# A change to a kernel

A Trainium2 kernel in raw Bass. Each change is traced through the code before it is run; then its result is given, and at the end why.

## The inputs

From the reference program:

~~~python
kernel_name = 'mk_macaron_d1_jaxref_r8_e3f896'
~~~

The reference program's inputs, by name, type and shape:

~~~text
L0_attn_x: float32 [1, 2048, 128]
L0_attn_wq: float32 [128, 128]
L0_attn_bq: float32 [128]
L0_attn_wk: float32 [128, 128]
L0_attn_bk: float32 [128]
L0_attn_wv: float32 [128, 128]
L0_attn_bv: float32 [128]
L0_attn_wo: float32 [128, 128]
L0_attn_bo: float32 [128]
L0_ffn_W_fc: float32 [512, 128]
L0_ffn_ln_w: float32 [512]
L0_ffn_ln_b: float32 [512]
L0_ffn_W_proj: float32 [128, 512]
~~~

## The kernel

This version passes the check below. Parts that the changes do not touch are left out, as marked.

~~~python
from contextlib import ExitStack
import numpy as np
import concourse.bass as bass
from concourse import mybir
F32 = mybir.dt.float32
BF16 = mybir.dt.bfloat16
ALU = mybir.AluOpType
ACT = mybir.ActivationFunctionType
AX = mybir.AxisListType
P = 128
S = 2048
D = 128
H = 512
NH = 16
HD = D // NH
NT = S // P
CT = 4
NC = NT // CT
CS = CT * P
KH = H // P
LN_EPS = 1e-5
ABS_EPS = 1e-6
Q_PART = (0, 1, 0, 1, 2, 0)
K_PART = (0, 1, 1, 0, 0, 2)
HR = 64
R_QK = len(Q_PART) * HD
R_ALL = R_QK + 3
# ... lines 28 to 58 stand in the diff
SETUP_V = 9
W_DMAS = 11
C_TILE = CT
C_TWO = 2
C_EXP = 3
C_ONE = 1
C_RING = PRING // BATCH
def rope_tables():
# ... lines 67 to 69 left out
    sin = np.concatenate([-np.sin(ang), np.sin(ang)], 1)
    both = np.stack([cos, sin], 0).astype(np.float32)
# ... lines 72 to 77 stand in the diff
        def sem(name):
            return ctx.enter_context(nc.semaphore(name))
        ps = ctx.enter_context(nc.psum_tensor("ps", [P, 8, 512], F32))
        psb = ps[:, :, :].bitcast(BF16)
        FC, TP = 0, 7
        PR = (6, 4)
        TR = (4, 5, 6)
        A0, EXP, PO = 0, (4, 5, 7), 6
# ... lines 86 to 92 stand in the diff
        hid = ring[:, 0:KH, :]
        sq = ring[:, KH:2 * KH, :]
        sqsum = ring[:, 2 * KH:3 * KH - 1, :]
        XT = ring[:, 3 * KH - 1, :]
        xn = sb("xn", [P, CT, D])
        st = sb("st", [P, NT, 6])
        mv = sb("mv", [P, NT, 2])
# ... lines 100 to 107 left out
        ident = sb("ident", [P, P])
        identb = sb("identb", [P, P], BF16)
        ones = sb("ones", [P, P])
# ... lines 111 to 124 left out
        lnb = sb("lnb", [P, KH])
        lnbB = sb("lnbB", [P, KH, P])
        halfb = sb("halfb", [P, D])
        w_n = sb("w_n", [P, 4, D])
        WT = sb("WT", [P, 4, D])
# ... lines 130 to 133 left out
        qs = X[:, 2 * CT:4 * CT, :].rearrange("p (n t) d -> p n t d", n=2)
        terms = sb("terms", [P, 2, CT, NH, HR], BF16)
# ... lines 136 to 144 stand in the diff
        cuts = sb("cuts", [P, 2, 2 * CT])
# ... lines 146 to 156 stand in the diff
        ident0 = sem("ident0")
        consts = sem("consts")
# ... lines 159 to 167 left out
        h_ready = sem("h_ready")
        sq_ready = sem("sq_ready")
# ... lines 170 to 173 left out
        x1_ready = sem("x1_ready")
# ... lines 175 to 179 left out
        terms_k = sem("terms_k")
        terms_q = sem("terms_q")
# ... lines 182 to 189 stand in the diff
        p_ready = sem("p_ready")
        pv_done = sem("pv_done")
        po_free = sem("po_free")
        m_step = sem("m_step")
# ... lines 194 to 208 stand in the diff
        def _(sp):
# ... lines 210 to 230 stand in the diff
        def _(pool):
            g = nc.gpsimd
            for free, credit in ((xt_done, C_ONE), (xt_ready, C_ONE), (h_ready, C_TILE), (pr_ready, C_ONE),
                                 (sq_ready, C_ONE), (hid_used, C_ONE),
                                 (x1_ready, C_TWO), (qk_ev, C_TILE), (terms_k, C_ONE), (terms_q, C_ONE),
                                 (t_done, TURNS), (t_ev, C_EXP), (p_ready, C_EXP), (pv_done, C_RING),
                                 (po_free, C_ONE)):
# ... lines 238 to 255 stand in the diff
            g.memset(eps[:, :], LN_EPS)
            g.memset(WpC[:, :, D:D + 1], 1.0)
            g.memset(ones[:, :], 1.0).then_inc(consts, 1)
            pool.wait_ge(consts, 1)
            def ln_scale(which, c, b):
                n = c + NC * which + 1
                pool.wait_ge(ln_mv, n)
                t = slice(b * CT, (b + 1) * CT)
                g.tensor_tensor(ve[:, t], mv[:, t, 1], eps[:, :], ALU.add).then_inc(ln_ve, 1)
                pool.wait_ge(ln_ve, n)
                g.tensor_tensor(rs[:, t], ve[:, t], half_neg[:, :], ALU.pow).then_inc(ln_rs, 1)
# ... lines 267 to 282 stand in the diff
            pool.wait_ge(v_set, 1)
            g.memset(Vx[:, :, 0:NH * VW].rearrange("p t (h n) -> p t h n", n=VW)[:, :, :, HD:VW], 1.0)
# ... lines 285 to 291 stand in the diff
                    ln_scale(1, c + 1, 0)
# ... lines 293 to 303 left out
                g.tensor_tensor(chunk(X2, c), chunk(X1, c),
                                biasB[:, 3, :].unsqueeze(1).broadcast_to([P, CT, D]), ALU.add).then_inc(xb_ready, 1)
            with pool.Fori(0, NC - 1) as c:
# ... lines 307 to 347 stand in the diff
            def rows_of(src, c, i):
                return src[:, bass.ds(c * CT + i, 1), :].rearrange("p t d -> p (t d)")
            def row_stats(src, c, b):
                for i in range(CT):
                    v.bn_stats(st[:, b * CT + i, :], rows_of(src, c, i))
                dve.drain()
                for i in range(CT):
                    last = v.bn_aggr(mv[:, b * CT + i, :], st[:, b * CT + i, :])
                last.then_inc(ln_mv, 1)
            def norm_rows(which, src, c, b):
# ... lines 358 to 367 stand in the diff
            def link(ins):
                chain[0] += 1
                ins.then_inc(setup_v, 1)
                dve.wait_ge(setup_v, chain[0])
# ... lines 372 to 392 left out
            norm_rows(0, X, 0, 0)
            dve.wait_ge(w_in, 16 * W_DMAS)
# ... lines 395 to 402 stand in the diff
            norm_rows(0, X, 2, 2)
# ... lines 404 to 411 left out
            def square(p, c, k):
                dve.wait_ge(h_ready, (c + p * NC) * KH + k + C_TILE + 1)
                v.tensor_tensor(sq[:, k, :], hid[:, k, :], hid[:, k, :], ALU.mult)
            def add_square(k):
                dve.drain()
                return v.tensor_tensor(sqsum[:, k - 1, :], sqsum[:, k - 2, :] if k > 1 else sq[:, 0, :],
                                       sq[:, k, :], ALU.add)
# ... lines 419 to 422 left out
            def variance(p, c, parity):
                o = results(parity)
                dve.wait_ge(pr_ready, c + p * NC + C_ONE + 1)
                v.tensor_scalar(by_bank(mean2[:, :]), o[:, :, :, D], 2.0 / H, None, ALU.mult)
                v.tensor_scalar(by_bank(var4[:, :]), o[:, :, :, D + 1], 4.0 / H, 4.0 * LN_EPS, ALU.mult, ALU.add)
                dve.drain()
                v.tensor_tensor(msq4[:, :], mean2[:, :], mean2[:, :], ALU.mult)
                dve.drain()
                v.tensor_tensor(var4[:, :], var4[:, :], msq4[:, :], ALU.subtract)
                dve.drain()
                v.tensor_scalar(var4[:, :], var4[:, :], 4.0 * LN_EPS, None, ALU.max).then_inc(h_var, 1)
            def update(p, c, parity):
                o = results(parity)
                dst = (X1, Y)[p]
                dve.wait_ge(xb_ready, c + 2 * p * NC + 1)
                dve.wait_ge(h_rs, c + p * NC + 1)
# ... lines 439 to 473 stand in the diff
                return t[:, n, :, :].rearrange("p t (h d) -> p (t h) d", d=HD)
            def term(n, r):
                return terms[:, n, :, :, :].rearrange("p t h r -> p (t h) r")[:, :, r * HD:(r + 1) * HD]
            def project_chunk(c, more):
# ... lines 478 to 490 left out
                done = [0]
# ... lines 492 to 528 left out
                dve.wait_ge(t_done, c * TURNS + TURNS)
# ... lines 530 to 533 left out
                assert (k0, k2, done[0]) == (*K_CUT, QSTEPS)
# ... lines 535 to 647 stand in the diff
            act.dma_start(lnw[:, :], ln_w.rearrange("(k p) -> p k", p=P), allow_slow_non_contiguous=True)\
# ... lines 649 to 651 left out
            for n, w in enumerate((wq, wk, wv, wo)):
                act.dma_start(w_n[:, n, :], w).then_inc(w_in, 16)
# ... lines 654 to 656 left out
            def take_xt(slot, c, to):
                act.wait_ge(xt_done, c + NC * slot + C_ONE + 1)
# ... lines 659 to 681 left out
            def project_chunk(c, more):
# ... lines 683 to 692 left out
                for m in range(TURNS):
                    to, e = (QT, KT)[m // 4], m % 4
                    act.wait_ge(t_done, c * TURNS + m + TURNS + 1)
                    a.copy(to[:, 2 * e:2 * e + 2, bass.ds(c * CS, CS)],
                           psb[:, TR[m % 3], :].rearrange("p (j n) -> p j n", j=2)).then_inc(t_ev, 1)
            take_xt(1, 0, XT)
# ... lines 699 to 729 stand in the diff
            t = nc.tensor
            def put_xt(slot, c):
                pe.wait_ge(xn_ready, c + NC * slot + 1)
                pe.wait_ge(xt_ready, c + NC * slot + C_ONE)
# ... lines 734 to 736 left out
            def expand_block(p, c, k):
                pe.wait_ge(h_ready, (c + p * NC) * KH + k + 1)
                t.matmul(ps[:, FC + k, :], WfcT[:, k * P:(k + 1) * P], XF[:, bass.ds(c * CS, CS)],
                         start=True, stop=True).then_inc(fc_ready, 1)
            def expand(p, c):
                for k in range(KH):
                    expand_block(p, c, k)
# ... lines 744 to 748 left out
            t.matmul(ps[:, TP, 0:2], ones[:, :], asum[:, :], start=True, stop=True).then_inc(setup_p, 1)
# ... lines 750 to 754 left out
            warm(WARM, TR[2])
            def other_weights():
# ... lines 757 to 763 stand in the diff
                    last = t.matmul(ps[:, TR[1], D:2 * D], ones[:, :], WpS[:, k, :], start=(k == 0),
                                    stop=(k == KH - 1))
                last.then_inc(setup_p, 1)
            put_xt(0, 0)
            pe.wait_ge(xt_ready, C_ONE + 1)
# ... lines 769 to 772 left out
            pe.wait_ge(xt_ready, C_ONE + 2)
            expand(0, 1)
            put_xt(0, 3)
            pe.wait_ge(xt_ready, NC + C_ONE)
            pe.wait_ge(setup_v, SETUP_V)
            def out_tile(i, parity):
                bank = PR[parity] + i // 2
# ... lines 780 to 786 stand in the diff
                                        start=(k == 0), stop=(k == KH - 1))
                last.then_inc(hid_used, 1)
            def sum_squares(p, c, parity):
                pe.wait_ge(sq_ready, c + p * NC + C_ONE + 1)
                for i in range(CT):
# ... lines 792 to 811 stand in the diff
                for i in range(CT):
                    pe.wait_ge(qk_ev, c * CT + i + 1)
                    t.matmul(ps[:, FC + i, 0:3 * D], XT[:, i * P:(i + 1) * P],
                             WT[:, 0:3, :].rearrange("p n d -> p (n d)"), start=True, stop=True).then_inc(qkv_ready, 1)
            def turn_terms(c, m):
                n, e = m // 4, m % 4
                if e == 0:
                    pe.wait_ge((terms_q, terms_k)[n], c + C_ONE + 1)
                pe.wait_ge(t_ev, c * TURNS + (C_EXP if m < 3 else m + 1))
# ... lines 821 to 828 left out
            pe.wait_ge(x1_ready, NC + C_TWO)
            with pe.Fori(0, NC - 1) as c:
                put_xt(1, c + 1)
# ... lines 832 to 925 stand in the diff
                    pe.wait_ge(qk_ev, NT + C_TILE)
# ... lines 927 to 968 stand in the diff
def kernel(**inputs):
# ... lines 970 to 985 left out
~~~

## The check

Each version is built for the chip and then run in the instruction-level simulator with its race detector on. The run must end, and the outputs must be finite and agree with the reference within bounds. A version can fail by a data race, a semaphore race, a deadlock, NaN or inf, wrong values, a read of memory that it has not written, or a refusal by the build. The simulator fills memory that was never written with NaN and refuses most reads of bytes that still belong to an earlier tile.

## Change 1, to the kernel above

~~~diff
--- before.py
+++ after.py
@@ -28,31 +28,25 @@
 PAIRS = NH // 2
 SCALE = float(1.0 / np.sqrt(np.float32(HD)))
 TURNS = 2 * PAIRS // 2
-VW = HD + 1
+VW = 2 * HD
 VCOLS = NH * VW + 32 - VW
 A_STEP = 2 * CT * 2
 B_STEP = 2 * NT
 BATCH = 4
 NB = B_STEP // BATCH
-LEAD = 23
+LEAD = 25
 PRING = 16
-SHARED_AT = 12
-SPLIT = 2 * SHARED_AT
-TOP_AT = 2 * A_STEP - LEAD
+NG = NC * PAIRS
+UNITS = NG * A_STEP
+CUT_AT = 2
+SUM_AT = 3
+REC_AT = 8
 OUT_AT = 4
-A_IT = PAIRS * A_STEP
-B_IT = PAIRS * B_STEP
-PV_IT = PAIRS * NB
-SLOT_IT = PAIRS * (A_STEP + 1)
-def unit_slot(n):
-    return n + max(0, (n - LEAD - SHARED_AT) // A_STEP + 2)
-def shared_slot(w, last=False):
-    units = LEAD + A_STEP * w + SHARED_AT
-    return (min(units, A_IT) if last else units) + w + 1
-TURN_ORDER = [("T", 0), ("T", 1), ("F", 0), ("T", 2), ("F", 1), ("F", 2), ("T", 3), ("F", 3)]
-TURNED = {x: n for n, x in enumerate(TURN_ORDER)}
-LATE = {(6, 5): ("T", 0), (6, 6): ("O", 0), (6, 7): ("T", 1), (7, 0): ("O", 1), (7, 1): ("F", 0),
-        (7, 2): ("T", 2), (7, 3): ("O", 2), (7, 5): ("F", 1), (7, 7): ("F", 2)}
+ROW_DMAS = 4
+OD_DMAS = 8
+LATE = {(NG - 2, 5): ("O", 0), (NG - 2, 6): ("O", 1), (NG - 2, 7): ("O", 2),
+        (NG - 1, 1): ("F", 0), (NG - 1, 3): ("F", 1), (NG - 1, 5): ("F", 2)}
+LAST_COL = 2 * (D + 2) + 4
 QSTEPS = 12
 K_CUT = (9, 12)
 WARM = 10
@@ -72,6 +66,7 @@
     return np.ascontiguousarray(both.reshape(2, NT, P, HD).transpose(2, 0, 1, 3))
 def macaron(nc, x, wq, bq, wk, bk, wv, bv, wo, bo, w_fc, ln_w, ln_b, w_proj, out):
     rope_dram = nc.inline_tensor(rope_tables(), name="rope_tables").ap()
+    sums = nc.dram_tensor("head_sums", [NG, P, CS], F32, kind="Internal").ap()
     with ExitStack() as ctx:
         def sb(name, shape, dt=F32):
             return ctx.enter_context(nc.sbuf_tensor(name, shape, dt))
@@ -86,7 +81,6 @@
         X = sb("X", [P, NT, D])
         X1 = sb("X1", [P, NT, D])
         X2 = sb("X2", [P, NT, D])
-        AO = X
         Y = X1
         XB = sb("XB", [P, NT, D])
         ring = sb("ring", [P, PRING, CS])
@@ -136,9 +130,10 @@
         KT = sb("KT", [P, PAIRS, S], BF16)
         QT = sb("QT", [P, PAIRS, S], BF16)
         XF = QT[:, 0:2, :].rearrange("p j n -> p (j n)").bitcast(F32)
-        XO = QT[:, 2, 0:2 * CS].bitcast(F32).rearrange("p (i d) -> p i d", d=D)
-        XOT = QT[:, 3, 0:2 * CS].bitcast(F32)
-        QS = sb("QS", [P, PAIRS, CS], BF16)
+        OT = X[:, :, :].rearrange("p t d -> p (t d)")
+        late_rows = terms[:, :, :, :, :].rearrange("p n t h r -> p (n t h r)").bitcast(F32)
+        OD = late_rows[:, 0:4 * CS].rearrange("p (s n) -> p s n", s=4)
+        xl = late_rows[:, 4 * CS:8 * CS].rearrange("p (c t d) -> p c t d", c=NC, t=CT)
         Vx = sb("Vx", [P, NT, VCOLS])
         mh = sb("mh", [P, 2, A_STEP])
         top = sb("top", [P, 2 * CT])
@@ -146,11 +141,10 @@
         zeros = sb("zeros", [P, 2 * CT])
         warm_in = sb("warm_in", [P, H], BF16)
         table = sb("table", [P, 2])
-        mp = sb("mp", [P, 2, 2 * 3 * CT], BF16)
-        mrow = sb("mrow", [2 * 3 * CT, 2, P], BF16)
+        mp = sb("mp", [P, 2, 32], BF16)
+        mrow = sb("mrow", [P, 2, 32], BF16)
         outT = sb("outT", [P, 2, CS])
-        pick = sb("pick", [P, 2 * VW])
-        rec = sb("rec", [P, 2, CT, 2, 1])
+        wo_n = sb("wo_n", [P, D])
         x_in = sem("x_in")
         w_in = sem("w_in")
         wf_in = sem("wf_in")
@@ -182,8 +176,7 @@
         t_done = sem("t_done")
         t_ev = sem("t_ev")
         v_set = sem("v_set")
-        q_in = [sem(f"q_in{j}") for j in range(PAIRS)]
-        m_in = [sem(f"m_in{j}") for j in range(PAIRS)]
+        m_in = [[sem(f"m_in{h}_{j}") for j in range(PAIRS)] for h in range(2)]
         a_ready = sem("a_ready")
         a_free = sem("a_free")
         b_ready = sem("b_ready")
@@ -194,15 +187,26 @@
         top_ready = sem("top_ready")
         mp_ready = sem("mp_ready")
         rows_ready = sem("rows_ready")
-        rec_ready = sem("rec_ready")
-        xo_ready = sem("xo_ready")
+        o_out = [sem(f"o_out{x}") for x in range(2)]
+        od_in = sem("od_in")
+        od_sum = sem("od_sum")
+        od_rec = sem("od_rec")
+        ot_ready = sem("ot_ready")
         turned = sem("turned")
         taken = sem("taken")
         o_ready = sem("o_ready")
+        y_ready = sem("y_ready")
         y_out = sem("y_out")
         block = ctx.enter_context(nc.Block())
-        def late_banks(c):
-            return (PR[1] + 1, PR[1]) if c == NC - 1 else (A0 + 1, A0 + 3)
+        def row_slots(h, j, c, a):
+            to = QT[HR * h + R_QK:HR * h + R_ALL, j, c * CS:(c + 1) * CS]
+            return to.rearrange("r (q a n) -> r q a n", q=CT, a=4)[:, :, a, :]
+        def late_tiles(bank):
+            return ps[:, bank, :].rearrange("p (t d) -> p t d", t=CT)
+        def o_tiles(c):
+            return late_tiles(A0 + c) if c < NC - 1 else ps[:, PR[1]:PR[1] + CT, LAST_COL:LAST_COL + D]
+        def f_tiles(c):
+            return late_tiles((A0 + 3, A0, A0 + 1)[c]) if c < NC - 1 else o_tiles(c)
         def chunk(t, c):
             return t[:, bass.ds(c * CT, CT), :]
         @block.sync
@@ -210,21 +214,39 @@
             sp.dma_start(wfc_n[:, :, :], w_fc.rearrange("(k p) d -> p k d", p=P)).then_inc(wf_in, 16)
             sp.dma_start(wpj_n[:, :], w_proj).then_inc(wf_in, 16)
             sp.dma_start(X[:, :, :], x.rearrange("a (t p) d -> p (a t) d", p=P)).then_inc(x_in, 16)
-            def rows(i, c):
-                j = i % PAIRS
-                sp.wait_ge(rows_ready, c * PAIRS + i + 1)
+            def rows(g):
+                j, c = g % PAIRS, g // PAIRS
+                sp.wait_ge(rows_ready, g + 1)
+                for a in range(4):
+                    sp.dma_start(row_slots(0, j, c, a), mrow[32 * a:32 * a + 3 * CT, g % 2, :])\
+                        .then_inc(m_in[0][j], 16)
+            def sums_out(g):
+                sp.wait_ge(po_free, g + C_ONE + 1)
+                sp.dma_start(sums[g], outT[:, g % 2, :]).then_inc(o_out[g % 2], 16)
+            def sums_in(c):
+                for x in range(2):
+                    sp.wait_ge(o_out[x], 16 * (c + 1) * PAIRS // 2)
+                if c:
+                    sp.wait_ge(ot_ready, c)
                 for h in range(2):
-                    dst = QS[HR * h + R_QK:HR * h + R_ALL, j, :].rearrange("r (q n) -> r q n", q=CT)
-                    sp.dma_start(dst, mrow[h * 3 * CT:(h + 1) * 3 * CT, i % 2, :]).then_inc(m_in[j], 16)
-            rows(0, 0)
-            with sp.Fori(0, NC - 1) as c:
-                for i in range(1, PAIRS + 1):
-                    rows(i, c)
-            for i in range(1, PAIRS):
-                rows(i, NC - 1)
-            with sp.Fori(0, NC) as c:
-                sp.wait_ge(x1_ready, c + 2 * NC + C_TWO + 1)
-                sp.dma_start(out.rearrange("a (t p) d -> p (a t) d", p=P)[:, bass.ds(c * CT, CT), :],
+                    for kind in range(2):
+                        for par in range(2):
+                            r = HR * h + 32 * par + HD * kind
+                            sp.dma_start(OD[HR * h:HR * (h + 1), 2 * kind + par, :],
+                                         sums[c * PAIRS:(c + 1) * PAIRS, r:r + HD, :]).then_inc(od_in, 16)
+            rows(0)
+            for g in range(NG):
+                if g:
+                    sums_out(g - 1)
+                if g + 1 < NG:
+                    rows(g + 1)
+                if g and g % PAIRS == 0:
+                    sums_in(g // PAIRS - 1)
+            sums_out(NG - 1)
+            sums_in(NC - 1)
+            for c in range(NC):
+                sp.wait_ge(y_ready, c + 1)
+                sp.dma_start(out.rearrange("a (t p) d -> p (a t) d", p=P)[:, c * CT:(c + 1) * CT, :],
                              chunk(Y, c)).then_inc(y_out, 16)
             sp.wait_ge(y_out, 16 * NC)
         @block.gpsimd
@@ -238,18 +260,12 @@
                 pool.sem_inc(free, credit)
             g.memset(ident[:, :], 0.0)
             g.memset(identb[:, :], 0.0)
-            g.memset(pick[:, :], 0.0).then_inc(ident0, 1)
+            g.memset(mp[:, :, :], 0.0).then_inc(ident0, 1)
             pool.wait_ge(ident0, 1)
             g.affine_select(out=ident[:, :], in_=ident[:, :], compare_op=ALU.not_equal, fill=1.0, base=0,
                             pattern=[[-1, P]], channel_multiplier=1)
             g.affine_select(out=identb[:, :], in_=identb[:, :], compare_op=ALU.not_equal, fill=1.0, base=0,
                             pattern=[[-1, P]], channel_multiplier=1)
-            for par in range(2):
-                g.affine_select(out=pick[:, :].rearrange("p (h n) -> p h n", h=2),
-                                in_=pick[:, :].rearrange("p (h n) -> p h n", h=2),
-                                compare_op=ALU.not_equal, fill=1.0, base=-32 * par,
-                                pattern=[[-64, 2], [-1, VW]], channel_multiplier=1).then_inc(ident0, 1)
-                pool.wait_ge(ident0, par + 2)
             g.memset(half_neg[:, :], -0.5)
             g.memset(zeros[:, :], 0.0)
             g.memset(warm_in[:, :], 1.0)
@@ -267,16 +283,9 @@
             def residual(p, c):
                 g.tensor_tensor(chunk(XB, c), chunk((X, X2)[p], c),
                                 halfb[:, :].unsqueeze(1).broadcast_to([P, CT, D]), ALU.add).then_inc(xb_ready, 1)
-            def ffn_chunk(p, c):
-                residual(p, c)
+            def hidden_scale(p, c):
                 pool.wait_ge(h_var, c + p * NC + 1)
                 g.tensor_tensor(rsh[:, :], var4[:, :], half_neg[:, :], ALU.pow).then_inc(h_rs, 1)
-            def ffn(p):
-                with pool.Fori(0, NC - 1) as c:
-                    ffn_chunk(p, c)
-                if p == 0:
-                    ln_scale(1, 0, 0)
-                ffn_chunk(p, NC - 1)
             for c in range(NC):
                 ln_scale(0, c, c)
             g.memset(Vx[:, :, :], 0.0).then_inc(v_set, 1)
@@ -285,7 +294,12 @@
             g.memset(terms[:, 0, :, :, R_QK:HR], 0.0)
             g.memset(terms[:, 1, :, :, R_QK:HR], 1.0).then_inc(v_set, 1)
             pool.wait_ge(setup_v, SETUP_V)
-            ffn(0)
+            with pool.Fori(0, NC - 1) as c:
+                residual(0, c)
+                hidden_scale(0, c)
+            ln_scale(1, 0, 0)
+            residual(0, NC - 1)
+            hidden_scale(0, NC - 1)
             pool.wait_ge(w_in, 16 * W_DMAS)
             def project_chunk(c, more):
                 if more:
@@ -307,41 +321,59 @@
                 project_chunk(c, True)
             project_chunk(NC - 1, False)
             MSTEPS = 4
-            def cut_max(i, c):
+            def cut_max(i):
                 done = [0]
                 def step(ins):
                     done[0] += 1
                     ins.then_inc(m_step, 1)
-                    pool.wait_ge(m_step, (c * PAIRS + i) * MSTEPS + done[0])
+                    pool.wait_ge(m_step, i * MSTEPS + done[0])
                 def by_head(t):
                     return t.rearrange("p (h q) -> p h q", h=2)
-                parts = mp[:, i % 2, :].rearrange("p (h r q) -> p h r q", h=2, r=3)
+                parts = mp[:, i % 2, 0:2 * 3 * CT].rearrange("p (h r q) -> p h r q", h=2, r=3)
                 whole, zero = by_head(top[:, :]), by_head(zeros[:, :])
                 left, rest = by_head(cuts[:, 0, :]), by_head(cuts[:, 1, :])
-                pool.wait_ge(top_ready, c * PAIRS + i + 1)
+                pool.wait_ge(top_ready, i + 1)
+                if i >= 2:
+                    pool.wait_ge(rows_ready, i - 1)
                 step(g.tensor_tensor(parts[:, :, 0, :], zero, whole, ALU.subtract))
                 step(g.tensor_tensor(left, whole, parts[:, :, 0, :], ALU.add))
                 step(g.tensor_tensor(parts[:, :, 1, :], zero, left, ALU.subtract))
                 step(g.tensor_tensor(rest, left, parts[:, :, 1, :], ALU.add))
                 g.tensor_tensor(parts[:, :, 2, :], zero, rest, ALU.subtract).then_inc(mp_ready, 1)
                 assert done[0] == MSTEPS
-            def load_q(j, c):
-                g.dma_start(QS[:, j, :], QT[:, j, bass.ds(c * CS, CS)]).then_inc(q_in[j], 16)
-            pool.wait_ge(t_ev, C_EXP + TURNS)
-            for j in range(PAIRS):
-                load_q(j, 0)
-            cut_max(0, 0)
-            cut_max(1, 0)
-            with pool.Fori(1, NC) as c:
-                for j in range(PAIRS):
-                    pool.wait_ge(b_ready, c * B_IT - B_IT + (j + 1) * B_STEP)
-                    load_q(j, c)
-                    cut_max(j + 2 - PAIRS, c)
-            for i in range(2, PAIRS):
-                cut_max(i, NC - 1)
-            for c in range(NC):
+            def rows(i):
+                j, c = i % PAIRS, i // PAIRS
+                pool.wait_ge(rows_ready, i + 1)
+                for a in range(4):
+                    g.dma_start(row_slots(1, j, c, a), mrow[32 * a + 3 * CT:32 * a + 6 * CT, i % 2, :])\
+                        .then_inc(m_in[1][j], 16)
+            def add_sums(c):
+                pool.wait_ge(od_in, 16 * OD_DMAS * (c + 1))
+                g.tensor_tensor(OD[:, 2, :], OD[:, 2, :], OD[:, 3, :], ALU.add).then_inc(od_sum, 1)
+                g.tensor_tensor(OD[:, 0, :], OD[:, 0, :], OD[:, 1, :], ALU.add).then_inc(od_sum, 1)
+            def divide(c):
+                pool.wait_ge(od_sum, 2 * (c + 1))
+                pool.wait_ge(od_rec, c + 1)
+                g.tensor_tensor(OT[:, c * CS:(c + 1) * CS], OD[:, 0, :], OD[:, 3, :], ALU.mult).then_inc(ot_ready, 1)
+            pool.wait_ge(t_ev, C_EXP + TURNS * NC)
+            for i in range(NG):
+                cut_max(i)
+                rows(i)
+                if i >= PAIRS and i % PAIRS == SUM_AT:
+                    add_sums(i // PAIRS - 1)
+                if i >= PAIRS and i % PAIRS == SUM_AT + 1:
+                    divide(i // PAIRS - 1)
+            for c in range(NC - 1):
                 ln_scale(2, c, c)
-            ffn(1)
+                residual(1, c)
+            hidden_scale(1, 0)
+            add_sums(NC - 1)
+            divide(NC - 1)
+            hidden_scale(1, 1)
+            ln_scale(2, NC - 1, NC - 1)
+            residual(1, NC - 1)
+            hidden_scale(1, 2)
+            hidden_scale(1, 3)
         @block.vector
         def _(dve):
             v = nc.vector
@@ -358,10 +390,8 @@
                 dve.wait_ge(ln_rs, c + NC * which + 1)
                 if which < 2:
                     dve.wait_ge(xt_done, c + NC * which + C_ONE)
-                elif c:
-                    dve.wait_ge(turned, TURNED["F", c - 1] + 1)
                 for i in range(CT):
-                    last = v.tensor_scalar(xn[:, i, :], rows_of(src, c, i), mv[:, b * CT + i, 0:1],
+                    last = v.tensor_scalar(xl[:, c, i, :] if which == 2 else xn[:, i, :], rows_of(src, c, i), mv[:, b * CT + i, 0:1],
                                            rs[:, b * CT + i:b * CT + i + 1], ALU.subtract, ALU.mult)
                 last.then_inc(xn_ready, 1)
             chain = [0]
@@ -395,8 +425,9 @@
             dve.wait_ge(consts, 1)
             for k in range(KH):
                 v.tensor_scalar(WpS[:, k, :], WpT[:, k, :], lnw[:, k:k + 1], None, ALU.mult)
-                last = v.tensor_scalar(lnbB[:, k, :], ones[:, :], lnb[:, k:k + 1], None, ALU.mult)
-            link(last)
+                v.tensor_scalar(lnbB[:, k, :], ones[:, :], lnb[:, k:k + 1], None, ALU.mult)
+            link(v.tensor_copy(wo_n[:, :].rearrange("p (h j d) -> p h j d", h=2, j=PAIRS),
+                               w_n[:, 3, :].rearrange("p (j h d) -> p h j d", j=PAIRS, h=2)))
             norm_rows(0, X, 1, 1)
             row_stats(X, 2, 2)
             row_stats(X, 3, 3)
@@ -439,35 +470,33 @@
                 for i in range(CT):
                     last = v.scalar_tensor_tensor(rows_of(dst, c, i), o[:, i // 2, i % 2, 0:D],
                                                   rsh[:, i:i + 1], rows_of(XB, c, i), ALU.mult, ALU.add)
-                last.then_inc(x1_ready, 1)
-            def ffn(p):
-                def chunk_and_next(c, parity):
-                    square(p, c + 1, 0)
-                    variance(p, c, parity)
-                    square(p, c + 1, 1)
-                    add_square(1)
-                    square(p, c + 1, 2)
-                    add_square(2)
-                    update(p, c, parity)
-                    square(p, c + 1, 3)
-                    add_square(3).then_inc(sq_ready, 1)
-                with dve.Fori(0, NC // 2 - 1) as d:
-                    chunk_and_next(2 * d, 0)
-                    chunk_and_next(2 * d + 1, 1)
-                if p == 0:
-                    dve.wait_ge(x1_ready, C_TWO + 1)
-                    row_stats(X1, 0, 0)
-                chunk_and_next(NC - 2, 0)
-                if p == 0:
-                    norm_rows(1, X1, 0, 0)
-                variance(p, NC - 1, 1)
-                update(p, NC - 1, 1)
-            for k in range(KH):
-                square(0, 0, k)
-                if k:
-                    last = add_square(k)
-            last.then_inc(sq_ready, 1)
-            ffn(0)
+                last.then_inc((x1_ready, y_ready)[p], 1)
+            def squares(p, c):
+                for k in range(KH):
+                    square(p, c, k)
+                    if k:
+                        last = add_square(k)
+                last.then_inc(sq_ready, 1)
+            def chunk_and_next(p, c, parity):
+                square(p, c + 1, 0)
+                variance(p, c, parity)
+                square(p, c + 1, 1)
+                add_square(1)
+                square(p, c + 1, 2)
+                add_square(2)
+                update(p, c, parity)
+                square(p, c + 1, 3)
+                add_square(3).then_inc(sq_ready, 1)
+            squares(0, 0)
+            with dve.Fori(0, NC // 2 - 1) as d:
+                chunk_and_next(0, 2 * d, 0)
+                chunk_and_next(0, 2 * d + 1, 1)
+            dve.wait_ge(x1_ready, C_TWO + 1)
+            row_stats(X1, 0, 0)
+            chunk_and_next(0, NC - 2, 0)
+            norm_rows(1, X1, 0, 0)
+            variance(0, NC - 1, 1)
+            update(0, NC - 1, 1)
             dve.wait_ge(v_set, 2)
             dve.wait_ge(x1_ready, NC + C_TWO)
             def by_head(t, n):
@@ -535,113 +564,68 @@
             with dve.Fori(0, NC - 1) as c:
                 project_chunk(c, True)
             project_chunk(NC - 1, False)
-            def slot_banks(s):
-                return slice(A0 + 2 * (s % 2), A0 + 2 * (s % 2) + 2)
-            def row_max(n, c):
-                s, u = unit_slot(n), n % A_STEP
+            def row_max(n):
+                u = n % A_STEP
                 h, q, half_ = u % 2, u // 2 % CT, u // (2 * CT)
-                dve.wait_ge(a_ready, c * SLOT_IT + s + 1)
+                dve.wait_ge(a_ready, n + 1)
                 at = (h * CT + q) * 2 + half_
+                bank = A0 + 2 * (n % 2)
                 v.tensor_reduce(mh[:, n // A_STEP % 2, at:at + 1],
-                                ps[:, slot_banks(s), :].rearrange("p a b -> p (a b)"),
-                                AX.X, ALU.max).then_inc(a_free, 1)
-            def whole_max(i, c):
-                dve.wait_ge(a_free, c * SLOT_IT + unit_slot((i + 1) * A_STEP - 1) + 1)
-                if type(c) is not int or i:
-                    dve.wait_ge(mp_ready, c * PAIRS + i)
+                                ps[:, bank:bank + 2, :].rearrange("p a b -> p (a b)"), AX.X, ALU.max).then_inc(a_free, 1)
+            def whole_max(i):
+                dve.wait_ge(a_free, (i + 1) * A_STEP)
+                if i:
+                    dve.wait_ge(mp_ready, i)
                 v.tensor_reduce(top[:, :], mh[:, i % 2, :].rearrange("p (m n) -> p m n", n=2), AX.X, ALU.max)\
                     .then_inc(top_ready, 1)
-            def shared(w, c, last=False):
-                s = shared_slot(w, last)
-                dve.wait_ge(a_ready, c * SLOT_IT + s + 1)
-                if not last or w < PAIRS - 1:
-                    done = v.tensor_copy(mrow[:, (w + 1) % 2, :], psb[0:2 * 3 * CT, A0 + 2 * (s % 2) + 1, 0:P])
-                    done.then_inc(rows_ready, 1)
-                if type(c) is int and w <= 0 and not last:
-                    dve.wait_ge(rows_ready, w + 2)
-                    dve.sem_inc(a_free, 1)
-                    return
-                i = w - 1
-                o = ps[:, A0 + 2 * (s % 2), 0:CT * 2 * VW].rearrange("p (q h n) -> p q h n", q=CT, h=2)
-                v.reciprocal(rec[:, i % 2], o[:, :, :, HD:VW]).then_inc(rec_ready, 1)
-                dve.wait_ge(rec_ready, c * PAIRS + i + 1)
-                v.tensor_tensor(AO[:, bass.ds(c * CT, CT), i * 2 * HD:(i + 1) * 2 * HD]
-                                .rearrange("p q (h d) -> p q h d", h=2),
-                                o[:, :, :, 0:HD], rec[:, i % 2].broadcast_to([P, CT, 2, HD]), ALU.mult)\
-                    .then_inc(a_free, 1)
-            def steps(w, start, stop, c, last=False):
-                for pos in range(start, stop):
-                    n = w * A_STEP + LEAD + pos
-                    if not last or n < A_IT:
-                        row_max(n, c)
-                    if pos == TOP_AT and (not last or w < PAIRS - 1):
-                        whole_max(w + 1, c)
-                    if pos == SHARED_AT - 1:
-                        shared(w, c, last)
-            for n in range(LEAD):
-                row_max(n, 0)
-                if n == A_STEP:
-                    whole_max(0, 0)
-                if n == LEAD - A_STEP + SHARED_AT - 1:
-                    shared(-1, 0)
-            steps(0, 0, SHARED_AT, 0)
-            with dve.Fori(0, NC - 1) as c:
-                steps(0, SHARED_AT, A_STEP, c)
-                for w in range(1, PAIRS):
-                    steps(w, 0, A_STEP, c)
-                steps(PAIRS, 0, SHARED_AT, c)
-            steps(0, SHARED_AT, A_STEP, NC - 1, True)
-            for w in range(1, PAIRS - 1):
-                steps(w, 0, A_STEP, NC - 1, True)
-            def output_rows(c):
-                if c:
-                    dve.wait_ge(turned, TURNED["T", c - 1] + 1)
-                v.tensor_copy(XO, chunk(AO, c)).then_inc(xo_ready, 1)
-            def take(kind, c):
-                dve.wait_ge(turned, TURNED[kind, c] + 1)
-                v.tensor_copy(XOT if kind == "T" else XF[:, c * CS:(c + 1) * CS], ps[:, late_banks(c)[0], :])\
-                    .then_inc(taken, 1)
+            def max_rows(i):
+                dve.wait_ge(mp_ready, i + 1)
+                if i >= 2:
+                    for h in range(2):
+                        dve.wait_ge(m_in[h][(i - 2) % PAIRS], 16 * ROW_DMAS * ((i - 2) // PAIRS + 1))
+                v.transpose(mrow[:, i % 2, :], mp[:, i % 2, :]).then_inc(rows_ready, 1)
+            def reciprocals(c):
+                dve.wait_ge(od_sum, 2 * (c + 1))
+                v.reciprocal(OD[:, 3, :], OD[:, 2, :]).then_inc(od_rec, 1)
+            for n in range(UNITS):
+                row_max(n)
+                g, u = n // A_STEP, n % A_STEP
+                if u == A_STEP - 1:
+                    whole_max(g)
+                if g and u == CUT_AT - 1:
+                    max_rows(g - 1)
+                if g > PAIRS and g % PAIRS == SUM_AT + 1 and u == REC_AT:
+                    reciprocals(g // PAIRS - 1)
+            max_rows(NG - 1)
+            def take(c):
+                dve.wait_ge(turned, c + 1)
+                v.tensor_copy(XF[:, c * CS:(c + 1) * CS].rearrange("p (t d) -> p t d", t=CT), f_tiles(c)).then_inc(taken, 1)
             def output_chunk(c):
                 dve.wait_ge(o_ready, c + 1)
-                v.tensor_tensor(chunk(X2, c), ps[:, late_banks(c)[1], :].rearrange("p (t d) -> p t d", t=CT),
-                                chunk(X2, c), ALU.add).then_inc(x1_ready, 1)
+                v.tensor_tensor(chunk(X2, c), o_tiles(c), chunk(X2, c), ALU.add).then_inc(x1_ready, 1)
                 dve.wait_ge(x1_ready, c + NC + C_TWO + 1)
                 row_stats(X2, c, c)
-            for j in range(4):
-                dve.wait_ge(q_in[j], NC * 16)
-            dve.wait_ge(a_free, (NC - 1) * SLOT_IT + shared_slot(0) + 1)
             dve.wait_ge(xb_ready, 2 * NC)
-            output_rows(0)
-            take("T", 0)
-            output_rows(1)
-            output_chunk(0)
-            take("T", 1)
-            output_rows(2)
-            norm_rows(2, X2, 0, 0)
-            output_chunk(1)
-            take("F", 0)
-            norm_rows(2, X2, 1, 1)
-            take("T", 2)
-            output_chunk(2)
-            shared(PAIRS - 1, NC - 1, True)
-            take("F", 1)
-            norm_rows(2, X2, 2, 2)
-            take("F", 2)
-            shared(PAIRS, NC - 1, True)
-            dve.wait_ge(a_free, (NC - 1) * SLOT_IT + shared_slot(PAIRS, True) + 1)
-            output_rows(3)
-            take("T", 3)
-            square(1, 0, 0)
-            square(1, 0, 1)
-            output_chunk(3)
-            add_square(1)
-            square(1, 0, 2)
-            norm_rows(2, X2, 3, 3)
-            add_square(2)
-            square(1, 0, 3)
-            add_square(3).then_inc(sq_ready, 1)
-            take("F", 3)
-            ffn(1)
+            for c in range(NC - 1):
+                output_chunk(c)
+            dve.wait_ge(b_ready, (NG - 4) * B_STEP)
+            for c in range(NC - 1):
+                norm_rows(2, X2, c, c)
+                if c:
+                    take(c - 1)
+            take(NC - 2)
+            squares(1, 0)
+            chunk_and_next(1, 0, 0)
+            reciprocals(NC - 1)
+            chunk_and_next(1, 1, 1)
+            output_chunk(NC - 1)
+            variance(1, 2, 0)
+            norm_rows(2, X2, NC - 1, NC - 1)
+            update(1, 2, 0)
+            take(NC - 1)
+            squares(1, NC - 1)
+            variance(1, NC - 1, 1)
+            update(1, NC - 1, 1)
         @block.scalar
         def _(act):
             a = nc.scalar
@@ -699,31 +683,23 @@
             with act.Fori(0, NC - 1) as c:
                 project_chunk(c, True)
             project_chunk(NC - 1, False)
-            def exp_unit(k, c):
-                act.wait_ge(b_ready, c * B_IT + k + 1)
+            def exp_tile(g, k):
+                n = g * B_STEP + k
+                act.wait_ge(b_ready, n + 1)
                 if k % BATCH == 0:
-                    act.wait_ge(pv_done, c * PV_IT + k // BATCH + 1)
-                a.activation(ring[:, k % PRING, :], ps[:, EXP[k % C_EXP], :], ACT.Exp, scale=SCALE)\
-                    .then_inc(p_ready, 1)
-            def take_out(i, c):
-                act.wait_ge(pv_done, c * PV_IT + (i + 1) * NB + C_RING)
-                act.wait_ge(a_ready, c * SLOT_IT + shared_slot(i - 1, type(c) is int) + 1)
-                a.copy(outT[:, i % 2, :], ps[:, PO, :]).then_inc(po_free, 1)
-            def exps(w, start, stop, c):
-                for k in range(start, stop):
-                    exp_unit(w * B_STEP + k, c)
-                    if k == OUT_AT and (w or type(c) is not int):
-                        take_out(w - 1, c)
-            exps(0, 0, SPLIT, 0)
-            with act.Fori(0, NC - 1) as c:
-                exps(0, SPLIT, B_STEP, c)
-                for w in range(1, PAIRS):
-                    exps(w, 0, B_STEP, c)
-                exps(PAIRS, 0, SPLIT, c)
-            exps(0, SPLIT, B_STEP, NC - 1)
-            for w in range(1, PAIRS):
-                exps(w, 0, B_STEP, NC - 1)
-            take_out(PAIRS - 1, NC - 1)
+                    act.wait_ge(pv_done, n // BATCH + 1)
+                a.activation(ring[:, n % PRING, :], ps[:, EXP[n % C_EXP], :], ACT.Exp, scale=SCALE).then_inc(p_ready, 1)
+            def take_out(g):
+                act.wait_ge(pv_done, (g + 1) * NB + C_RING)
+                if g >= 2:
+                    act.wait_ge(o_out[g % 2], 16 * (g // 2))
+                a.copy(outT[:, g % 2, :], ps[:, PO, :]).then_inc(po_free, 1)
+            for g in range(NG):
+                for k in range(B_STEP):
+                    exp_tile(g, k)
+                    if g and k == OUT_AT:
+                        take_out(g - 1)
+            take_out(NG - 1)
             ffn(1)
         @block.tensor
         def _(pe):
@@ -757,7 +733,7 @@
                 pe.wait_ge(setup_v, 7)
                 pe.wait_ge(w_in, 16 * W_DMAS)
                 for n in range(4):
-                    t.transpose(ps[:, TR[0], n * P:(n + 1) * P], w_n[:, n, :], ident[:, :])
+                    t.transpose(ps[:, TR[0], n * P:(n + 1) * P], w_n[:, n, :] if n < 3 else wo_n[:, :], ident[:, :])
                 for k in range(KH):
                     t.matmul(ps[:, TR[1], 0:D], lnbB[:, k, :], WpT[:, k, :], start=(k == 0), stop=(k == KH - 1))
                 for k in range(KH):
@@ -780,7 +756,10 @@
                 return ps[:, bank, i % 2 * (D + 2):(i % 2 + 1) * (D + 2)]
             def contract(p, c, parity):
                 pe.wait_ge(h_ready, (c + p * NC + 1) * KH + C_TILE)
-                pe.wait_ge(x1_ready, c + 2 * p * NC + C_TWO - 1)
+                if p == 0:
+                    pe.wait_ge(x1_ready, c + C_TWO - 1)
+                elif c >= 2:
+                    pe.wait_ge(y_ready, c - 1)
                 for i in range(CT):
                     for k in range(KH):
                         last = t.matmul(out_tile(i, parity)[:, 0:D + 1], hid[:, k, i * P:(i + 1) * P], WpC[:, k, :],
@@ -792,20 +771,16 @@
                     last = t.matmul(out_tile(i, parity)[:, D + 1:D + 2], sqsum[:, KH - 2, i * P:(i + 1) * P],
                                     ones[:, 0:1], start=True, stop=True)
                 last.then_inc(pr_ready, 1)
-            def ffn(p):
-                def both(c, parity):
-                    contract(p, c, parity)
-                    sum_squares(p, c, parity)
-                with pe.Fori(0, NC // 2 - 1) as d:
-                    both(2 * d, 0)
-                    if p:
-                        pe.wait_ge(taken, TURNED["F", NC - 1] + 1)
-                    expand(p, 2 * d + 2)
-                    both(2 * d + 1, 1)
-                    expand(p, 2 * d + 3)
-                both(NC - 2, 0)
-                both(NC - 1, 1)
-            ffn(0)
+            def both(p, c, parity):
+                contract(p, c, parity)
+                sum_squares(p, c, parity)
+            with pe.Fori(0, NC // 2 - 1) as d:
+                both(0, 2 * d, 0)
+                expand(0, 2 * d + 2)
+                both(0, 2 * d + 1, 1)
+                expand(0, 2 * d + 3)
+            both(0, NC - 2, 0)
+            both(0, NC - 1, 1)
             pe.wait_ge(h_ready, NC * KH + C_TILE)
             def project(c):
                 pe.wait_ge(xt_ready, c + NC + C_ONE + 1)
@@ -832,94 +807,54 @@
                 project(c + 1)
                 for m in range(TURNS):
                     turn_terms(c, m)
-            def slot_free(s, c):
-                if type(c) is not int or c or s >= 2:
-                    pe.wait_ge(a_free, c * SLOT_IT + s - 1)
-            def max_mm(m, c):
+            def max_mm(m):
                 n, x = m // 2, m % 2
-                i, u, s = n // A_STEP, n % A_STEP, unit_slot(n)
-                j = i % PAIRS
+                g, u = n // A_STEP, n % A_STEP
+                j, c = g % PAIRS, g // PAIRS
                 h, q, half = u % 2, u // 2 % CT, u // (2 * CT)
-                if x == 0:
-                    if u == 0:
-                        pe.wait_ge(q_in[j], (c + i // PAIRS + 1) * 16)
-                    slot_free(s, c)
                 rows = slice(HR * h, HR * h + R_QK)
-                mm = t.matmul(ps[:, A0 + 2 * (s % 2) + x, :], QS[rows, j, q * P:(q + 1) * P],
+                if x == 0 and n >= 2:
+                    pe.wait_ge(a_free, n - 1)
+                at = c * CS + q * P
+                mm = t.matmul(ps[:, A0 + 2 * (n % 2) + x, :], QT[rows, j, at:at + P],
                               KT[rows, j, (2 * half + x) * 512:(2 * half + x + 1) * 512], start=True, stop=True)
                 if x:
                     mm.then_inc(a_ready, 1)
-            def exp_mm(i, k, c):
+            def exp_mm(g, k):
                 b, r4 = k // BATCH, k % BATCH
                 h, kt = r4 // 2, 2 * b + r4 % 2
-                n, j = i * B_STEP + k, i % PAIRS
+                n, j, c = g * B_STEP + k, g % PAIRS, g // PAIRS
+                rows = slice(HR * h, HR * h + R_ALL)
                 if k == 0:
-                    pe.wait_ge(m_in[j], (c + i // PAIRS + 1) * 32)
-                pe.wait_ge(p_ready, c * B_IT + n + (C_EXP if n == SPLIT else 1))
-                rows = slice(HR * h, HR * h + R_ALL)
-                t.matmul(ps[:, EXP[n % C_EXP], :], KT[rows, j, kt * P:(kt + 1) * P], QS[rows, j, :],
+                    for h in range(2):
+                        pe.wait_ge(m_in[h][j], (c + 1) * 16 * ROW_DMAS)
+                if n >= C_EXP:
+                    pe.wait_ge(p_ready, n + 1)
+                t.matmul(ps[:, EXP[n % C_EXP], :], KT[rows, j, kt * P:(kt + 1) * P], QT[rows, j, c * CS:(c + 1) * CS],
                          start=True, stop=True).then_inc(b_ready, 1)
-            def pv_batch(i, b, c):
+            def pv_batch(g, b):
                 if b == 0:
-                    pe.wait_ge(po_free, c * PAIRS + i + C_ONE)
-                pe.wait_ge(p_ready, c * B_IT + i * B_STEP + (b + 1) * BATCH + C_EXP)
+                    pe.wait_ge(po_free, g + C_ONE)
+                pe.wait_ge(p_ready, g * B_STEP + (b + 1) * BATCH + C_EXP)
                 for r4 in range(BATCH):
                     h, kt = r4 // 2, 2 * b + r4 % 2
-                    col = (2 * (i % PAIRS) + h) * VW
+                    col = (2 * (g % PAIRS) + h) * VW
                     mm = t.matmul(ps[32 * r4:32 * r4 + 32, PO, :], Vx[:, kt, col:col + 32],
                                   ring[:, (b * BATCH + r4) % PRING, :], start=(b == 0), stop=(b == NB - 1))
                 mm.then_inc(pv_done, 1)
-            def shared(w, c, last=False):
-                s = shared_slot(w, last)
-                if not last or w < PAIRS - 1:
-                    pe.wait_ge(mp_ready, c * PAIRS + w + 2)
-                slot_free(s, c)
-                if not last or w < PAIRS - 1:
-                    mm = t.transpose(psb[0:2 * 3 * CT, A0 + 2 * (s % 2) + 1, 0:P], mp[:, (w + 1) % 2, :],
-                                     identb[:, :])
-                if type(c) is not int or w > 0 or last:
-                    pe.wait_ge(po_free, c * PAIRS + w + C_ONE)
-                    for q in range(CT):
-                        mm = t.matmul(ps[:, A0 + 2 * (s % 2), q * 2 * VW:(q + 1) * 2 * VW],
-                                      outT[:, (w - 1) % 2, q * P:(q + 1) * P], pick[:, :], start=True, stop=True)
-                mm.then_inc(a_ready, 1)
-            def steps(w, start, stop, c, last=False):
-                for k in range(start, stop):
-                    exp_mm(w, k, c)
-                    m = w * B_STEP + k + 2 * LEAD
-                    if not last or m < 2 * A_IT:
-                        max_mm(m, c)
-                    if k % BATCH == BATCH - 1:
-                        b = k // BATCH
-                        if b:
-                            pv_batch(w, b - 1, c)
-                        elif w or type(c) is not int:
-                            pv_batch(w - 1, NB - 1, c)
-                    if k == SPLIT - 1:
-                        shared(w, c, last)
-                    if last and k % BATCH == BATCH - 1 and (w, k // BATCH) in LATE:
-                        late(*LATE[w, k // BATCH])
             def late(kind, c):
                 if kind == "O":
-                    pe.wait_ge(taken, TURNED["T", c] + 1)
-                    pe.wait_ge(x1_ready, c + NC + C_TWO)
+                    pe.wait_ge(ot_ready, c + 1)
+                    pe.wait_ge(a_free, UNITS)
                     for i in range(CT):
-                        last = t.matmul(ps[:, late_banks(c)[1], i * D:(i + 1) * D], XOT[:, i * P:(i + 1) * P],
-                                        WT[:, 3, :], start=True, stop=True)
+                        at = c * CS + i * P
+                        last = t.matmul(o_tiles(c)[:, i, :], OT[:, at:at + P], WT[:, 3, :], start=True, stop=True)
                     last.then_inc(o_ready, 1)
-                    return
-                if kind == "T":
-                    pe.wait_ge(xo_ready, c + 1)
                 else:
                     pe.wait_ge(xn_ready, c + 2 * NC + 1)
-                if TURNED[kind, c]:
-                    pe.wait_ge(taken, TURNED[kind, c])
-                else:
-                    pe.wait_ge(a_free, (NC - 1) * SLOT_IT + shared_slot(PAIRS - 2, True) + 1)
-                for i in range(CT):
-                    last = t.transpose(ps[:, late_banks(c)[0], i * P:(i + 1) * P], (XO if kind == "T" else xn)[:, i, :],
-                                       ident[:, :])
-                last.then_inc(turned, 1)
+                    for i in range(CT):
+                        last = t.transpose(f_tiles(c)[:, i, :], xl[:, c, i, :], ident[:, :])
+                    last.then_inc(turned, 1)
             for m in range(TURNS):
                 turn_terms(NC - 1, m)
                 if m == 2:
@@ -927,42 +862,41 @@
                     pe.wait_ge(t_ev, TURNS * NC // 2 + C_EXP)
                 if m >= 2:
                     for x in range(2):
-                        max_mm(2 * (m - 2) + x, 0)
+                        max_mm(2 * (m - 2) + x)
             for m in range(2 * (TURNS - 2), 2 * LEAD):
                 if m == A_STEP:
                     pe.wait_ge(t_ev, TURNS * NC + C_EXP)
-                max_mm(m, 0)
+                max_mm(m)
                 if m >= A_STEP and m % 2:
                     warm(1, EXP[1])
-                if m == 2 * (LEAD - A_STEP) + SPLIT - 1:
-                    shared(-1, 0)
             pe.wait_ge(xt_ready, 2 * NC + C_ONE)
-            steps(0, 0, SPLIT, 0)
-            with pe.Fori(0, NC - 1) as c:
-                steps(0, SPLIT, B_STEP, c)
-                for w in range(1, PAIRS):
-                    steps(w, 0, B_STEP, c)
-                steps(PAIRS, 0, SPLIT, c)
-            steps(0, SPLIT, B_STEP, NC - 1, True)
-            for w in range(1, PAIRS):
-                steps(w, 0, B_STEP, NC - 1, True)
-            pv_batch(PAIRS - 1, NB - 1, NC - 1)
-            shared(PAIRS, NC - 1, True)
-            pe.wait_ge(taken, TURNED["F", 2] + 1)
-            pe.wait_ge(a_free, (NC - 1) * SLOT_IT + shared_slot(PAIRS - 1, True) + 1)
-            expand_block(1, 0, 0)
-            expand_block(1, 0, 1)
-            pe.wait_ge(p_ready, NC * B_IT + C_EXP)
-            late("T", 3)
-            pe.wait_ge(a_free, (NC - 1) * SLOT_IT + shared_slot(PAIRS, True) + 1)
-            pe.wait_ge(x1_ready, 2 * NC + C_TWO - 1)
-            expand_block(1, 0, 2)
-            expand_block(1, 0, 3)
-            pe.wait_ge(po_free, NC * PAIRS + C_ONE)
-            late("O", 3)
+            for g in range(NG):
+                for k in range(B_STEP):
+                    n = g * B_STEP + k
+                    exp_mm(g, k)
+                    if n + 2 * LEAD < 2 * UNITS:
+                        max_mm(n + 2 * LEAD)
+                    if k % BATCH == BATCH - 1:
+                        b = n // BATCH - 1
+                        if b >= 0:
+                            pv_batch(b // NB, b % NB)
+                        if (g, k // BATCH) in LATE:
+                            late(*LATE[g, k // BATCH])
+            pv_batch(NG - 1, NB - 1)
+            pe.wait_ge(taken, NC - 1)
+            expand(1, 0)
+            pe.wait_ge(p_ready, NG * B_STEP + C_EXP)
+            pe.wait_ge(po_free, NG + C_ONE)
             expand(1, 1)
-            late("F", 3)
-            ffn(1)
+            both(1, 0, 0)
+            expand(1, 2)
+            both(1, 1, 1)
+            late("O", NC - 1)
+            both(1, 2, 0)
+            late("F", NC - 1)
+            pe.wait_ge(taken, NC)
+            expand(1, 3)
+            both(1, 3, 1)
 _INS = ['L0_attn_x', 'L0_attn_wq', 'L0_attn_bq', 'L0_attn_wk', 'L0_attn_bk', 'L0_attn_wv', 'L0_attn_bv',
         'L0_attn_wo', 'L0_attn_bo', 'L0_ffn_W_fc', 'L0_ffn_ln_w', 'L0_ffn_ln_b', 'L0_ffn_W_proj']
 _OUTS = [((1, S, D), 'float32')]
~~~

### Trace

1. Hunks in order.
 - Constants: VW 9→16, LEAD 25, NG=32, UNITS=512, a new LATE table, LAST_COL=264.
 - DRAM scratch `head_sums`. AO, QS, pick, rec, XO and XOT go. OT aliases X; OD and xl alias `terms`; mp and mrow are reshaped; wo_n is new.
 - Semaphores m_in[h][j], o_out, od_in, od_sum, od_rec, ot_ready, y_ready. Helpers `row_slots`, `o_tiles`, `f_tiles`.
 - SP: rows, sums_out, sums_in, all unrolled. Pool: cut_max, half the rows, add_sums, divide. DVE: max_rows by 32×32 transpose, reciprocals, a new tail. ACT: unrolled exps and take_out. PE: QT read directly, a new LATE schedule, a new FFN tail.

2. Space: Vx grows from 16·167·4=10688 to 16·272·4=17408 bytes. QS gives back 8·512·2=8192, and the other changes are small. No growth.

3. Are the max rows laid out correctly? mp column x = h·12+r·4+q. A blockwise transpose gives mrow[32a+x, n] = mp[32a+n, x]. `row_slots` picks token q·128+32a+n, in rows 48:51 of half h. The source slices `32*a:32*a+12` and `+12:+24` match. Columns 24..31 of mp come from the opening memset. QT rows 48..63 were zeros, and `max_mm` reads only rows 0..47, so the DMA does not meet those reads.

4. Row semaphores. m_in[h][j] gets 4 DMAs of 16 per chunk, from SP for h=0 and Pool for h=1. `exp_mm` waits 64(c+1). `max_rows(i)` waits for the DMAs of i-2 before reusing mrow; `cut_max(i)` waits rows_ready i-1 before reusing mp; `whole_max(i)` waits mp_ready i before reusing top. Closed.

5. Does LEAD=25 stall? exp of g needs max_rows(g), which follows unit 16g+17. At the start of g PE has issued units through 16g+24. Trip g=0: units 0..24 are issued, and DVE reaches 17. Middle g=8: through 152, against 145 needed. Tail: max_rows(31) follows the loop at unit 511. No stall.

6. Sums path. Parity x of o_out gets 4 DMAs per chunk; sums_in(0) waits 64 on both, with no later sums_out issued. take_out(2) waits o_out[0]≥16 before overwriting outT[0]. od_in waits 128(c+1), which is 8 DMAs. For c=1, sums_in waits ot_ready 1, so OD is free. reciprocals(0) at unit 200 needs add_sums(0), which follows rows(11) at unit 193. divide(0) comes at i=12, after top_ready 13 (unit 207). No cycle.

7. Values. PO rows 32·r4+0..7 hold P·V and 8..15 the denominator, because ones fill HD:VW. sums_in reads kind 0 at r and kind 1 at r+8. OD partition 64h+8j+d matches the wo_n column order (h j d). Is wo_n ready for the transpose? PE's wait on setup_v 7 also guards lnbB and WpS, whose link is this very increment, and DVE waited on w_in. Good.

8. XF aliases QT j=0,1, last read by PE in groups 24 and 25; take(0) follows a turned increment in group 31. `terms` was read before any sums existed. Both ordered. Late banks: O0..O2 use 0,1,2 and F0..F2 use 3,0,1. F1 waits xn_ready 10, after output_chunk(0) and output_chunk(1) have read banks 0 and 1. `a_free >= 512` covers the maxima. Clean.

9. FFN tail progress. DVE update(1,0) needs h_rs from hidden_scale(1,0), which Pool runs before add_sums(3). reciprocals(3) comes next, then divide(3), then hidden_scale(1,1). PE's both(1,1,1), late O3, both(1,2,0), late F3 follow. y_ready and taken are met in order, and xb_ready 12 arrives from residual(1,3). No deadlock.

10. Banks in that tail: `ps[:, PR[1]:PR[1]+CT, LAST_COL:LAST_COL + D]` is banks 4..7, columns 264..391. `out_tile` uses columns 0..259 of banks 6,7 (parity 0) or 4,5 (parity 1). Bytes are disjoint but the banks are shared. What orders PE's O3 writes against DVE's reads of chunk 1's results in banks 4,5?
 - PE: `both(1, 1, 1)` increments pr_ready, then `late("O", NC - 1)` waits only ot_ready 4 and a_free 512.
 - ot_ready 4 comes from divide(3), which needs od_rec 4. DVE signals it in `reciprocals(NC - 1)`, before `chunk_and_next(1, 1, 1)`.
 - DVE variance(1,1) waits pr_ready and reads columns D and D+1 of banks 4,5. update(1,1) waits h_rs from hidden_scale(1,1), which Pool issues after divide(3).
 So O3 is free to start before update(1,1) reads banks 4,5, and nothing orders the two.

11. Does another wait rescue it? a_free ended long ago, and the y_ready wait of contract(1,2) comes after O3. No.

12. The reverse pair: after o_ready, DVE output_chunk(3) reads banks 4..7 at 264..391. PE meanwhile runs both(1,2,0) into banks 6,7, waiting h_ready, y_ready 1 and sq_ready. y_ready 1 is update(1,0), before output_chunk(3), and sq_ready for chunk 2 comes from chunk_and_next(1,1,1), also before it. Unordered again. late F3 waits xn_ready 12, which precedes update(1,2) in DVE order, so F3 writes banks 6,7 while update reads them.

13. Is this harmless since the columns differ? The Trainium skill's PSUM page says a TensorE write and a VectorE access to one bank and quadrant collide even at disjoint columns, raising PSUM_COLLISION, and says to guard by bank × quadrant. All four quadrants are used here. The changed attention phase keeps engines apart by whole banks or semaphores; only this tail does not.

14. Weighing: layout, counts and progress close. The unordered shared banks 4..7 in the second FFN's tail remain, present on every schedule as a missing order. The forecast is a PSUM bank conflict, first between O3's matmuls and DVE's chunk 1 reads. The doubt is whether the detector judges PSUM by bank or by bytes; by bytes the version would pass.

Verdict before the run: it fails with a data race (chance of passing: 30 in 100).

### Result

The version failed with a data race.

~~~text
PsumBankConflict: PSUM bank conflict (core 0): PE WRITE(ps) and the earlier DVE READ(ps) both use PSUM bank 4, partitions 0-31, and nothing orders them: the earlier instruction is DVE instruction #924 and engine PE is only synchronized with DVE instructions through #921.
Prior Instruction I-2849 : DVE TensorScalarPtr out=[dt.float32@var4_set:[[4, 128], [1, 4]]] in=[dt.float32@ps_set+2177:[[4096, 128], [512, 2], [130, 2]], 0.0078125, 0.00004] op0=AluOpType.mult reverse0=False op1=AluOpType.add reverse1=False apply_transpose=False is_tensor_scalar_addr=False is_scalar_tensor_tensor=False is_tensor_tensor_scan=False negate_second_output=False 
Current Instruction I-11044 :  PE Matmult wait:S[a_free]>=512 out=[dt.float32@ps_set+2312:[[4096, 128], [1, 128]]] in=[dt.float32@WT_set+384:[[512, 128], [1, 128]], dt.float32@X_set+1536:[[2048, 128], [1, 128]]] start_tensor_calc=True stop_tensor_calc=True tile_size=(128, 128) tile_position=(0, 0) 
~~~

## Trying a fix

Step 10 found it: PE I-2849 against I-11044 is DVE `var4`'s read of bank 4, instruction #924, against O3's matmul, with PE synchronized only through #921. With the banks and the issue order kept, this repair adds that order, plus both orders missing in step 12: `output_chunk(3)` before `both(1, 2, 0)`, and `update(1, 2, 0)` before F3.

~~~diff
--- before.py
+++ after.py
@@ -892,6 +892,9 @@
             expand(1, 2)
             both(1, 1, 1)
+            pe.wait_ge(y_ready, 2)
             late("O", NC - 1)
+            pe.wait_ge(x1_ready, 2 * NC + C_TWO)
             both(1, 2, 0)
+            pe.wait_ge(y_ready, 3)
             late("F", NC - 1)
             pe.wait_ge(taken, NC)
~~~

`y_ready` 2 and 3 follow the updates of chunks 1 and 2; `x1_ready` 10 is two credits, four first updates and four output chunks. Each awaited DVE step needs only PE work issued before its wait, and Pool's `hidden_scale(1, 1)` and `hidden_scale(1, 2)` need nothing later, so no cycle appears. `taken` 4 already guards the last chunk. The remaining risk is a wrong value or race that the conflict hid in the unexecuted tail. Chance of passing: 84 in 100.

The patched version passed the check.

The pass confirms that the three waits together remove the conflict without a deadlock and with right values; none was tested alone, and the patched version was not run on a chip. The patch cures the fault. It gives up O3 beside `update(1, 1, 1)`, `both(1, 2, 0)` beside `output_chunk(3)`, and F3 beside `update(1, 2, 0)`. The try's "PE I-2849 against I-11044" is wrong: I-2849 is the DVE read, and I-11044 is the PE matmul. Its argument that no cycle appears also rests on the Activation engine's `ffn`, whose lines are left out; the pass bears it out.

## Why change 1 failed

The deciding rule is order by bank and quadrant. It comes from the PSUM page of the Trainium skill, which says that a real overlap raises PSUM_COLLISION and corrupts reads, so a run on a chip could end with that error and wrong values (not run).

The old kernel also used the `PR[1]` banks late, but issued O3 and F3 before the second FFN's first `contract`, with a `taken` wait before `both(2d + 1, 1)` wrote them.

The trace in hindsight. Steps 10 and 13 decided it: the right banks, the missing order through `reciprocals(NC - 1)`, and the bank rule despite disjoint columns. Recounted, 264, 17408 bytes, 16g+24 against 16g+17, unit 200 against 193, and the `xn_ready` counts 10 and 12 all hold. Step 7's "this very increment" rests on left-out `link` calls. The doubt in step 14, bank or bytes, is settled: the message reports disjoint columns of one bank. Step 12's further pairs, `output_chunk(3)` against `both(1, 2, 0)` and F3 against `update(1, 2, 0)`, were not reported; the patched version orders both, by `x1_ready` and by `y_ready` 3.

To carry over. When two engines use one PSUM bank, even at disjoint columns, check for an order by semaphores between their accesses, in whichever direction they follow each other, per bank and quadrant and not per column.
